# A change to a kernel

A Trainium2 kernel in Tile for eight cores. Each change is traced through the code before it is run; then its result is given, and at the end why.

## The inputs

From the reference program:

~~~python
kernel_name = 'mk_recurrent_d1_jaxref_r4_8e75fa'
~~~

The reference program's inputs, by name, type and shape, before any split over the cores:

~~~text
L0_attn_x: bfloat16 [8, 1024, 256]
L0_attn_Wq: bfloat16 [256, 256]
L0_attn_Wk: bfloat16 [256, 256]
L0_attn_Wv: bfloat16 [256, 256]
L0_attn_Wo: bfloat16 [256, 256]
L0_attn_rel_emb: bfloat16 [32, 16]
L0_ffn_router_weight: bfloat16 [8, 256]
L0_ffn_gate_up_proj: bfloat16 [8, 512, 256]
L0_ffn_down_proj: bfloat16 [8, 256, 256]
~~~

## The kernel

This version passes the check below. Lines that stand in the diff are not repeated here, as marked.

~~~python
import numpy as np
import ml_dtypes
from math import log
import concourse.bass as bass
# ... lines 5 to 16 stand in the diff
    return {
        "L0_attn_x": (MESH, None, None),
        "L0_ffn_gate_up_proj": (MESH, None, None),
        "L0_ffn_down_proj": (MESH, None, None),
    }
def _rope_table():
    inv = 1.0 / 10000.0 ** (np.arange(0, HD, 2, dtype=np.float32) / HD)
    fr = np.outer(np.arange(S, dtype=np.float32), inv)
    emb = np.concatenate([fr, fr], -1)
    blk = np.concatenate([np.cos(emb).T, np.sin(emb).T], 0)
    return np.tile(blk, (4, 1)).astype(np.float32)
def _buckets():
    rp = np.arange(256)
    large = 16 + (np.log(np.maximum(rp.astype(np.float32), 1.0) / np.float32(16)) / np.float32(log(8)) * np.float32(16)).astype(np.int32)
    return np.where(rp < 16, rp, np.minimum(large, 31))
def _bias_onehot():
    b = _buckets()
    o = np.zeros((33, 384), np.float32)
    for j in range(383):
        d = j - 127
        if d < 0:
            o[32, j] = 1.0
        else:
            o[b[d], j] += 1.0
            o[31, j] -= 1.0
    return o
# ... lines 43 to 85 stand in the diff
        VA = kp.tile([128, NT, H, 17], BF, name="VA")
        EB = kp.tile([128, H, 256], BF, name="EB")
        wall = kp.tile([128, 8, 1536], BF, name="wall")
# ... lines 89 to 274 stand in the diff
~~~

## The check

Each version is built for the chip and then run in the instruction-level simulator with its race detector on. The run must end, and the outputs must be finite and agree with the reference within bounds. A version can fail by a data race, a semaphore race, a deadlock, NaN or inf, wrong values, a read of memory that it has not written, or a refusal by the build. The simulator fills memory that was never written with NaN and refuses most reads of bytes that still belong to an earlier tile. Tile gives a tile its slot at its first write; tiles of one tag take their slots in the order in which the code first writes them, while other ready work may be reordered; a deadlock over slots is found when the kernel is built.

## Change 1, to the kernel above

~~~diff
--- before.py
+++ after.py
@@ -5,12 +5,16 @@
 from concourse import mybir
 F32 = mybir.dt.float32
 BF = mybir.dt.bfloat16
+I32 = mybir.dt.int32
+U32 = mybir.dt.uint32
 ACT = mybir.ActivationFunctionType
 ALU = mybir.AluOpType
 AX = mybir.AxisListType
 BFN = ml_dtypes.bfloat16
 S, D, H, HD, E, F = 1024, 256, 16, 16, 8, 256
 NT = S // 128
+NSL = 23
+RW = 260
 MESH = ("core_a", "core_b", "hbm")
 GROUP = [list(range(8))]
 def input_shard_spec():
@@ -43,43 +47,79 @@
 def _dupsum():
     r = np.arange(128)
     return ((r[:, None] // 32 == r[None] // 32) & (r[:, None] % 16 == r[None] % 16)).astype(np.float32)
+def _bf_consts():
+    i = np.eye(128, dtype=np.float32)
+    u = np.triu(np.ones((128, 128), np.float32), 1)
+    return np.concatenate([i, i[::-1], _dupsum(), u, np.ones((128, 128), np.float32)], 1).astype(BFN)
+def _row_ids():
+    t = np.arange(NT)[None, :, None] * 128 + np.arange(128)[:, None, None]
+    return (t + 1024 * np.arange(2)[None, None, :]).astype(np.int32)
+def _small_consts():
+    e = np.arange(8, dtype=np.float32)
+    t = np.arange(24, dtype=np.float32)
+    return np.tile(np.concatenate([e, t])[None], (128, 1)).astype(np.float32)
 def kernel(tc, ins, outs):
     nc = tc.nc
     x = ins["L0_attn_x"]
     out = outs[0]
-    c_id = nc.inline_tensor(np.eye(128, dtype=np.float32).astype(BFN), name="c_ident")
-    c_flip = nc.inline_tensor(np.eye(128, dtype=np.float32)[::-1].astype(BFN), name="c_flip")
+    c_bf = nc.inline_tensor(_bf_consts(), name="c_bf")
     c_rope = nc.inline_tensor(_rope_table(), name="c_rope")
     c_oh = nc.inline_tensor(_bias_onehot().astype(BFN), name="c_bias_onehot")
-    c_dup = nc.inline_tensor(_dupsum().astype(BFN), name="c_dupsum")
+    c_rid = nc.inline_tensor(_row_ids().reshape(128, 16), name="c_rid")
+    c_sm = nc.inline_tensor(_small_consts(), name="c_small")
     eb_dram = nc.dram_tensor("eb_scratch", [16, 384], BF)
-    with tc.sbuf_pool(name="const", bufs=1) as cp, tc.sbuf_pool(name="keep", bufs=1) as kp:
+    xg_d = nc.dram_tensor("xg_scratch", [NSL * 128, RW], BF)
+    y_d = nc.dram_tensor("y_scratch", [2 * S, D], BF)
+    with (
+        tc.sbuf_pool(name="const", bufs=1) as cp,
+        tc.sbuf_pool(name="keep", bufs=1) as kp,
+        tc.sbuf_pool(name="tmp", bufs=2) as tp,
+        tc.psum_pool(name="psS", bufs=2) as pS,
+        tc.psum_pool(name="psA", bufs=1) as pA,
+        tc.psum_pool(name="psM", bufs=3) as pM,
+    ):
+        def misc(dt=F32):
+            t = pM.tile([128, 512], F32, tag="m")
+            return t if dt == F32 else t[:].bitcast(BF)
         xb = kp.tile([128, NT, D], BF, name="xb")
-        nc.sync.dma_start(out=xb[:], in_=x[0].rearrange("(t p) d -> p t d", p=128))
-        ident = cp.tile([128, 128], BF, name="ident")
-        nc.scalar.dma_start(out=ident[:], in_=c_id[:, :])
-        flip = cp.tile([128, 128], BF, name="flip")
-        nc.scalar.dma_start(out=flip[:], in_=c_flip[:, :])
+        xr = x[0].rearrange("(t p) d -> p t d", p=128)
+        nc.sync.dma_start(out=xb[:, 0:4, :], in_=xr[:, 0:4, :])
+        nc.scalar.dma_start(out=xb[:, 4:8, :], in_=xr[:, 4:8, :])
+        cbf = cp.tile([128, 640], BF, name="cbf")
+        nc.sync.dma_start(out=cbf[:], in_=c_bf[:, :])
+        ident, flip, dup, utri, ones = (cbf[:, i * 128:(i + 1) * 128] for i in range(5))
         wraw = {}
         for nm in ("Wq", "Wk", "Wv", "Wo"):
-            w = cp.tile([128, 2, D], BF, name="w_" + nm)
-            (nc.scalar if nm in ("Wq", "Wv") else nc.sync).dma_start(out=w[:], in_=ins["L0_attn_" + nm][:, :].rearrange("(b p) n -> p b n", p=128))
-            wraw[nm] = w
+            wraw[nm] = cp.tile([128, 2, D], BF, name="w_" + nm)
+        def loadw(eng, nm):
+            eng.dma_start(out=wraw[nm][:], in_=ins["L0_attn_" + nm][:, :].rearrange("(b p) n -> p b n", p=128))
+        gu = cp.tile([128, 4, D], BF, name="gu")
+        nc.sync.dma_start(out=gu[:], in_=ins["L0_ffn_gate_up_proj"][0].rearrange("(b p) d -> p b d", p=128))
+        dn = cp.tile([128, 2, F], BF, name="dn")
+        nc.scalar.dma_start(out=dn[:], in_=ins["L0_ffn_down_proj"][0].rearrange("(b p) d -> p b d", p=128))
+        rw = cp.tile([E, D], BF, name="rw")
+        nc.scalar.dma_start(out=rw[:], in_=ins["L0_ffn_router_weight"][:, :])
+        loadw(nc.sync, "Wq")
+        loadw(nc.scalar, "Wk")
         rope = cp.tile([128, S], F32, name="rope")
         nc.sync.dma_start(out=rope[:], in_=c_rope[:, :])
-        dup = cp.tile([128, 128], BF, name="dup")
-        nc.scalar.dma_start(out=dup[:], in_=c_dup[:, :])
         oh = cp.tile([33, 384], BF, name="oh")
         nc.scalar.dma_start(out=oh[:], in_=c_oh[:, :])
         rel = cp.tile([33, H], BF, name="rel")
         nc.vector.memset(rel[:], -30000.0)
         nc.scalar.dma_start(out=rel[0:32, :], in_=ins["L0_attn_rel_emb"][:, :])
-        rw = cp.tile([E, D], BF, name="rw")
-        nc.scalar.dma_start(out=rw[:], in_=ins["L0_ffn_router_weight"][:, :])
-        gu = cp.tile([128, 4, D], BF, name="gu")
-        nc.sync.dma_start(out=gu[:], in_=ins["L0_ffn_gate_up_proj"][0].rearrange("(b p) d -> p b d", p=128))
-        dn = cp.tile([128, 2, F], BF, name="dn")
-        nc.sync.dma_start(out=dn[:], in_=ins["L0_ffn_down_proj"][0].rearrange("(b p) d -> p b d", p=128))
+        loadw(nc.sync, "Wv")
+        sm = cp.tile([128, 32], F32, name="sm")
+        nc.sync.dma_start(out=sm[:], in_=c_sm[:, :])
+        xn = kp.tile([128, NT, 2, RW], BF, name="xn")
+        rid = cp.tile([128, 16], I32, name="rid")
+        nc.sync.dma_start(out=rid[:], in_=c_rid[:, :])
+        loadw(nc.sync, "Wo")
+        fill = kp.tile([128, NSL, RW], BF, name="fill")
+        nc.gpsimd.memset(fill[:], 2.0)
+        nc.scalar.dma_start(out=xg_d[:, :].rearrange("(s p) d -> p s d", p=128), in_=fill[:])
+        for t in range(NT):
+            nc.gpsimd.tensor_copy(xn[:, t, :, 256:258].bitcast(I32), rid[:, 2 * t:2 * t + 2].unsqueeze(2))
         xnT = kp.tile([128, 2, S], BF, name="xnT")
         QT = [kp.tile([128, S], BF, name="QT%d" % g) for g in range(4)]
         KT = [kp.tile([128, S], BF, name="KT%d" % g) for g in range(4)]
@@ -89,186 +129,258 @@
         G = kp.tile([128, NT, D], F32, name="G")
         ctx = kp.tile([128, NT, D], BF, name="ctx")
         ymine = kp.tile([128, NT, D], BF, name="ymine")
-        with tc.psum_pool(name="ps1", bufs=2) as pp, tc.sbuf_pool(name="tmp1", bufs=2) as tp:
-            wmine = kp.tile([128, 1536], BF, name="wmine")
-            for db in range(2):
-                pt = pp.tile([128, 512], BF, tag="ptw")
-                for fb in range(4):
-                    nc.tensor.transpose(pt[:, fb * 128:(fb + 1) * 128], gu[:, fb, db * 128:(db + 1) * 128], ident[:])
-                nc.vector.tensor_copy(wmine[:, db * 512:(db + 1) * 512], pt[:])
-            pt = pp.tile([128, 512], BF, tag="ptw")
-            for fb in range(2):
-                for hb in range(2):
-                    nc.tensor.transpose(pt[:, fb * 256 + hb * 128: fb * 256 + hb * 128 + 128], dn[:, hb, fb * 128:(fb + 1) * 128], ident[:])
-            nc.vector.tensor_copy(wmine[:, 1024:1536], pt[:])
-            with tc.collective(replica_groups=GROUP, shared_outs=[wall[:]], sems=1) as cc:
-                (recv,) = cc.sems
-                cc.remote_dma_broadcast_einops(wall[:], wmine[:], remote_sem=recv, repeat="R p f -> S p R f")
-                cc.wait_inc(recv, 16, acquire=[wall[:]])
-            pb = pp.tile([128, 512], F32, tag="pa")
-            nc.tensor.matmul(pb[0:16, 0:384], lhsT=rel[:], rhs=oh[:], start=True, stop=True)
-            eb0 = tp.tile([16, 384], BF, name="eb0")
-            nc.scalar.activation(eb0[:], pb[0:16, 0:384], ACT.Exp)
-            nc.sync.dma_start(out=eb_dram[:, :], in_=eb0[:])
-            ebr = tp.tile([128, H, 256], BF, name="ebr", bufs=1)
-            nc.sync.dma_start(out=ebr[:], in_=bass.AP(eb_dram, 0, [[1, 128], [384, 16], [1, 256]]))
-            for h in range(0, H, 2):
-                pe = pp.tile([128, 512], F32, tag="pa")
-                nc.tensor.matmul(pe[:], lhsT=flip[:], rhs=ebr[:, h:h + 2, :].rearrange("p h c -> p (h c)"), start=True, stop=True)
-                nc.vector.tensor_copy(EB[:, h:h + 2, :].rearrange("p h c -> p (h c)"), pe[:])
-            st = tp.tile([128, NT, 6], F32, name="st")
-            mv = tp.tile([128, NT, 2], F32, name="mv")
-            for t in range(NT):
+        st = tp.tile([128, NT, 6], F32, name="st", bufs=1)
+        mv = tp.tile([128, NT, 2], F32, name="mv", bufs=1)
+        ve = tp.tile([128, NT], F32, name="ve", bufs=1)
+        mh = tp.tile([128, NT], F32, name="mh", bufs=1)
+        rstd = tp.tile([128, NT], F32, name="rstd", bufs=1)
+        nc.gpsimd.memset(mh[:], -0.5)
+        for hf in range(2):
+            ts = slice(4 * hf, 4 * hf + 4)
+            for t in range(4 * hf, 4 * hf + 4):
                 nc.vector.bn_stats(st[:, t, :], xb[:, t, :])
                 nc.vector.bn_aggr(mv[:, t, :], st[:, t, :])
-            ve = tp.tile([128, NT], F32, name="ve")
-            nc.vector.tensor_scalar(ve[:], mv[:, :, 1], 1e-5, None, ALU.add)
-            mh = tp.tile([128, NT], F32, name="mh")
-            nc.gpsimd.memset(mh[:], -0.5)
-            rstd = tp.tile([128, NT], F32, name="rstd")
-            nc.gpsimd.tensor_tensor(rstd[:], ve[:], mh[:], ALU.pow)
-            xn = tp.tile([128, NT, D], BF, name="xn")
+            nc.vector.tensor_scalar(ve[:, ts], mv[:, ts, 1], 1e-5, None, ALU.add)
+            nc.gpsimd.tensor_tensor(rstd[:, ts], ve[:, ts], mh[:, ts], ALU.pow)
+            for t in range(4 * hf, 4 * hf + 4):
+                nc.vector.tensor_scalar(xn[:, t, 0, 0:256], xb[:, t, :], mv[:, t, 0:1], rstd[:, t:t + 1], ALU.subtract, ALU.mult)
+                nc.gpsimd.tensor_copy(xn[:, t, 1, 0:256], xn[:, t, 0, 0:256])
+            for db in range(2):
+                px = misc(BF)
+                for i in range(4):
+                    nc.tensor.transpose(px[:, i * 128:(i + 1) * 128], xn[:, 4 * hf + i, 0, db * 128:(db + 1) * 128], ident)
+                nc.vector.tensor_copy(xnT[:, db, hf * 512:hf * 512 + 512], px[:, 0:512])
+        prt = misc(BF)
+        rwT = tp.tile([128, 2, E], BF, name="rwT", bufs=1)
+        for b in range(2):
+            nc.tensor.transpose(prt[:, b * 8:b * 8 + 8], rw[:, b * 128:(b + 1) * 128], ident[0:8, 0:8])
+        nc.vector.tensor_copy(rwT[:], prt[:, 0:16].rearrange("p (b e) -> p b e", b=2))
+        plg = misc()
+        for t in range(NT):
+            for b in range(2):
+                nc.tensor.matmul(plg[:, t * 8:t * 8 + 8], lhsT=xnT[:, b, t * 128:(t + 1) * 128], rhs=rwT[:, b, :], start=b == 0, stop=b == 1)
+        r1 = lambda shape, dt, nm: tp.tile(shape, dt, name=nm, bufs=1)
+        lg = r1([128, NT, E], F32, "lg")
+        nc.vector.tensor_copy(lg[:], plg[:, 0:64].rearrange("p (t e) -> p t e", t=NT))
+        srt = r1([128, NT, 8], F32, "srt")
+        ix = r1([128, NT, 8], U32, "ix")
+        for t in range(NT):
+            nc.vector.max(srt[:, t, :], lg[:, t, :])
+            nc.vector.max_index(ix[:, t, :], srt[:, t, :], lg[:, t, :])
+        ixf = r1([128, NT, 2], F32, "ixf")
+        nc.vector.tensor_copy(ixf[:], ix[:, :, 0:2])
+        pick = r1([128, NT, 2, E], BF, "pick")
+        nc.vector.tensor_tensor(pick[:].rearrange("p t k e -> p (t k) e"), ixf[:].rearrange("p t k -> p (t k)").unsqueeze(2).to_broadcast([128, 16, 8]),
+                                sm[:, 0:8].unsqueeze(1).to_broadcast([128, 16, 8]), ALU.is_equal)
+        both = r1([128, NT, E], BF, "both")
+        nc.vector.tensor_tensor(both[:], pick[:, :, 0, :], pick[:, :, 1, :], ALU.add)
+        prk = misc()
+        rk = prk[:, 0:72].rearrange("p (t e) -> p t e", e=8)
+        nc.tensor.matmul(rk[:, 0:8, :], lhsT=utri, rhs=both[:], start=True, stop=False, skip_group_check=True)
+        for t in range(NT):
+            nc.tensor.matmul(rk[:, t + 1:9, :], lhsT=ones, rhs=both[:, t, :].unsqueeze(1).to_broadcast([128, 8 - t, E]), start=False, stop=t == NT - 1, skip_group_check=True)
+        ni = r1([128, E], I32, "ni")
+        nc.vector.tensor_scalar(ni[:], rk[:, 8, :], 127.0, None, ALU.add)
+        ns = r1([128, E], I32, "ns")
+        nc.vector.tensor_scalar(ns[:], ni[:], 7, None, ALU.logical_shift_right)
+        nf = r1([128, E], F32, "nf")
+        nc.vector.tensor_copy(nf[:], ns[:])
+        one8 = r1([128, E], F32, "one8")
+        nc.gpsimd.memset(one8[:], 1.0)
+        end = r1([128, E], F32, "end")
+        nc.vector.tensor_tensor_scan(end[:], one8[:], nf[:], 0.0, ALU.mult, ALU.add)
+        beg = r1([128, E], F32, "beg")
+        nc.vector.tensor_tensor(beg[:], end[:], nf[:], ALU.subtract)
+        nc.vector.tensor_scalar(beg[:], beg[:], 128.0, None, ALU.mult)
+        slot = r1([128, NT, E], F32, "slot")
+        nc.vector.tensor_tensor(slot[:], rk[:, 0:8, :], beg[:].unsqueeze(1).to_broadcast([128, NT, E]), ALU.add)
+        sel = r1([128, NT, 2, E], F32, "sel")
+        nc.vector.tensor_tensor(sel[:], pick[:], slot[:].unsqueeze(2).to_broadcast([128, NT, 2, E]), ALU.mult)
+        sid = r1([128, NT, 2], F32, "sid")
+        nc.vector.tensor_reduce(sid[:], sel[:], AX.X, ALU.add)
+        sidx = r1([128, 16], U32, "sidx")
+        nc.vector.tensor_copy(sidx[:], sid[:].rearrange("p t k -> p (t k)"))
+        scat = []
+        for t in range(NT):
+            for k in range(2):
+                i = nc.gpsimd.indirect_dma_start(
+                    out=xg_d[:, :], out_offset=bass.IndirectOffsetOnAxis(ap=sidx[:, 2 * t + k:2 * t + k + 1], axis=0),
+                    in_=xn[:, t, k, :], in_offset=None)
+                for p in scat:
+                    tc.declare_no_dep(i.ins, p.ins, reason="slots are distinct")
+                scat.append(i)
+        cmpt = r1([128, 24, E], F32, "cmpt")
+        nc.vector.tensor_tensor(cmpt[:], end[:].unsqueeze(1).to_broadcast([128, 24, E]), sm[:, 8:32].unsqueeze(2).to_broadcast([128, 24, E]), ALU.is_le)
+        etf = r1([128, 24], F32, "etf")
+        nc.vector.tensor_reduce(etf[:], cmpt[:], AX.X, ALU.add)
+        eti = r1([128, 24], I32, "eti")
+        nc.vector.tensor_scalar(eti[:], etf[:], 7.0, None, ALU.min)
+        dd = r1([128, NT], F32, "dd")
+        nc.vector.tensor_tensor(dd[:], srt[:, :, 1], srt[:, :, 0], ALU.subtract)
+        ee = r1([128, NT], F32, "ee")
+        nc.scalar.activation(ee[:], dd[:], ACT.Exp)
+        wden = r1([128, NT], F32, "wden")
+        nc.vector.tensor_scalar(wden[:], ee[:], 2.0, 2.0, ALU.mult, ALU.add)
+        w1 = kp.tile([128, NT], F32, name="w1")
+        nc.vector.reciprocal(w1[:], wden[:])
+        w2 = kp.tile([128, NT], F32, name="w2")
+        nc.vector.tensor_tensor(w2[:], w1[:], ee[:], ALU.mult)
+        wmine = kp.tile([128, 1536], BF, name="wmine")
+        for db in range(2):
+            pt = misc(BF)
+            for fb in range(4):
+                nc.tensor.transpose(pt[:, fb * 128:(fb + 1) * 128], gu[:, fb, db * 128:(db + 1) * 128], ident)
+            nc.scalar.copy(wmine[:, db * 512:(db + 1) * 512], pt[:, 0:512])
+        pt = misc(BF)
+        for fb in range(2):
+            for hb in range(2):
+                nc.tensor.transpose(pt[:, fb * 256 + hb * 128: fb * 256 + hb * 128 + 128], dn[:, hb, fb * 128:(fb + 1) * 128], ident)
+        nc.scalar.copy(wmine[:, 1024:1536], pt[:, 0:512])
+        with tc.collective(replica_groups=GROUP, shared_outs=[wall[:]], sems=1) as cc:
+            (recv,) = cc.sems
+            cc.remote_dma_broadcast_einops(wall[:], wmine[:], remote_sem=recv, repeat="R p f -> S p R f")
+            cc.wait_inc(recv, 16, acquire=[wall[:]])
+        pb = misc()
+        nc.tensor.matmul(pb[0:16, 0:384], lhsT=rel[:], rhs=oh[:], start=True, stop=True)
+        eb0 = tp.tile([16, 384], BF, name="eb0", bufs=1)
+        nc.scalar.activation(eb0[:], pb[0:16, 0:384], ACT.Exp)
+        nc.sync.dma_start(out=eb_dram[:, :], in_=eb0[:])
+        ebr = tp.tile([128, H, 256], BF, name="ebr", bufs=1)
+        nc.sync.dma_start(out=ebr[:], in_=bass.AP(eb_dram, 0, [[1, 128], [384, 16], [1, 256]]))
+        def padded(nm):
+            wp = cp.tile([128, 2, H, 4, 8], BF, name="p_" + nm)
+            wv = wraw[nm][:].rearrange("p b (h u e) -> p b h u e", h=H, u=2)
+            for b in range(2):
+                nc.gpsimd.tensor_copy(wp[:, b, :, 0:2, :], wv[:, b])
+                nc.gpsimd.tensor_scalar(wp[:, b, :, 2, :], wv[:, b, :, 1, :], -1.0, 0.0, ALU.mult, ALU.add)
+                nc.gpsimd.tensor_copy(wp[:, b, :, 3, :], wv[:, b, :, 0, :])
+            return wp[:].rearrange("p b h u e -> p b (h u e)")
+        wqp, wkp = padded("Wq"), padded("Wk")
+        nc.gpsimd.memset(VA[:, :, :, 16:17], 1.0)
+        def qk(g, n):
+            sl = slice(n * 512, n * 512 + 512)
+            pq = misc()
+            for b in range(2):
+                nc.tensor.matmul(pq[:], lhsT=wqp[:, b, g * 128:(g + 1) * 128], rhs=xnT[:, b, sl], start=b == 0, stop=b == 1)
+            nc.vector.scalar_tensor_tensor(QT[g][:, sl], pq[:], 0.25, rope[:, sl], ALU.mult, ALU.mult)
+            pk = misc()
+            for b in range(2):
+                nc.tensor.matmul(pk[:], lhsT=wkp[:, b, g * 128:(g + 1) * 128], rhs=xnT[:, b, sl], start=b == 0, stop=b == 1)
+            ka = tp.tile([128, 512], BF, name="ka")
+            nc.vector.tensor_tensor(ka[:], pk[:], rope[:, sl], ALU.mult)
+            pd = misc()
+            nc.tensor.matmul(pd[:], lhsT=dup, rhs=ka[:], start=True, stop=True)
+            nc.scalar.copy(KT[g][:, sl], pd[:])
+        def vproj(t):
+            pv = misc()
+            for b in range(2):
+                nc.tensor.matmul(pv[:, 0:256], lhsT=xnT[:, b, t * 128:(t + 1) * 128], rhs=wraw["Wv"][:, b, :], start=b == 0, stop=b == 1)
+            nc.scalar.copy(VA[:, t, :, 0:16], pv[:, 0:256].rearrange("p (h e) -> p h e", h=H))
+        for n in range(2):
+            for t in range(4 * n, 4 * n + 4):
+                vproj(t)
+            for g in range(4):
+                qk(g, n)
+        for h in range(0, H, 2):
+            pe = misc()
+            nc.tensor.matmul(pe[:], lhsT=flip, rhs=ebr[:, h:h + 2, :].rearrange("p h c -> p (h c)"), start=True, stop=True)
+            nc.vector.tensor_copy(EB[:, h:h + 2, :].rearrange("p h c -> p (h c)"), pe[:])
+        yscat = []
+        with tc.high_priority(offset=0):
+            for pr in range(12):
+                nn = min(2, NSL - 2 * pr)
+                xgs = tp.tile([128, 2, RW], BF, tag="xgs", bufs=3)
+                nc.sync.dma_start(out=xgs[:, 0:nn, :], in_=xg_d[256 * pr:256 * pr + 128 * nn, :].rearrange("(s p) d -> p s d", p=128))
+                pt = misc(BF)
+                for i in range(nn):
+                    for db in range(2):
+                        nc.tensor.transpose(pt[:, (2 * i + db) * 128:(2 * i + db) * 128 + 128], xgs[:, i, db * 128:(db + 1) * 128], ident)
+                xgT = tp.tile([128, 4, 128], BF, tag="xgT", bufs=2)
+                nc.vector.tensor_copy(xgT[:, 0:2 * nn, :], pt[:, 0:256 * nn].rearrange("p (i q) -> p i q", q=128))
+                py = misc()
+                ysb = tp.tile([128, 2, D], BF, tag="ysb", bufs=3)
+                for i in range(nn):
+                    ti = 2 * pr + i
+                    wst = tp.tile([128, 1536], BF, tag="wst", bufs=3)
+                    er = nc.sync.value_load(eti[0:1, ti:ti + 1], min_val=0, max_val=7)
+                    nc.sync.dma_start(out=wst[:], in_=wall[:, bass.ds(er, 1), :].rearrange("p o f -> p (o f)"))
+                    pg = misc()
+                    for fb in range(4):
+                        for b in range(2):
+                            nc.tensor.matmul(pg[:, fb * 128:(fb + 1) * 128], lhsT=wst[:, b * 512 + fb * 128: b * 512 + fb * 128 + 128], rhs=xgT[:, 2 * i + b, :], start=b == 0, stop=b == 1)
+                    th = tp.tile([128, 256], BF, tag="th", bufs=2)
+                    nc.scalar.activation(th[:], pg[:, 0:256], ACT.Tanh, scale=0.5)
+                    ga = tp.tile([128, 256], F32, tag="ga", bufs=2)
+                    nc.vector.scalar_tensor_tensor(ga[:], th[:], 1.0, pg[:, 0:256], ALU.add, ALU.mult)
+                    hT = tp.tile([128, 2, 128], BF, tag="hT", bufs=2)
+                    nc.vector.tensor_tensor(hT[:].rearrange("p b q -> p (b q)"), ga[:], pg[:, 256:512], ALU.mult)
+                    for fb in range(2):
+                        nc.tensor.matmul(py[:, 256 * i:256 * i + 256], lhsT=hT[:, fb, :], rhs=wst[:, 1024 + fb * 256:1024 + fb * 256 + 256], start=fb == 0, stop=fb == 1)
+                nc.vector.tensor_copy(ysb[:, 0:nn, :], py[:, 0:256 * nn].rearrange("p (i d) -> p i d", i=nn))
+                for i in range(nn):
+                    w = nc.gpsimd.indirect_dma_start(
+                        out=y_d[:, :], out_offset=bass.IndirectOffsetOnAxis(ap=xgs[:, i, 256:258].bitcast(U32), axis=0),
+                        in_=ysb[:, i, :], in_offset=None, bounds_check=2 * S - 1, oob_is_err=False)
+                    for p in yscat:
+                        tc.declare_no_dep(w.ins, p.ins, reason="rows are distinct")
+                    yscat.append(w)
+            yy = kp.tile([128, 2, NT, D], BF, name="yy")
+            for k in range(2):
+                nc.sync.dma_start(out=yy[:, k], in_=y_d[k * S:(k + 1) * S, :].rearrange("(t p) d -> p t d", p=128))
             for t in range(NT):
-                nc.vector.tensor_scalar(xn[:, t, :], xb[:, t, :], mv[:, t, 0:1], rstd[:, t:t + 1], ALU.subtract, ALU.mult)
-            for db in range(2):
-                px = pp.tile([128, S], BF, tag="px")
-                for t in range(NT):
-                    nc.tensor.transpose(px[:, t * 128:(t + 1) * 128], xn[:, t, db * 128:(db + 1) * 128], ident[:])
-                nc.vector.tensor_copy(xnT[:, db, :], px[:])
-            def padded(nm):
-                wp = cp.tile([128, 2, H, 4, 8], BF, name="p_" + nm)
-                wv = wraw[nm][:].rearrange("p b (h u e) -> p b h u e", h=H, u=2)
+                z1 = tp.tile([128, D], F32, tag="z1")
+                nc.vector.tensor_scalar(z1[:], yy[:, 0, t, :], w1[:, t:t + 1], None, ALU.mult)
+                z = tp.tile([128, D], F32, tag="z")
+                nc.vector.scalar_tensor_tensor(z[:], yy[:, 1, t, :], w2[:, t:t + 1], z1[:], ALU.mult, ALU.add)
+                tz = tp.tile([128, D], F32, tag="tz")
+                nc.scalar.activation(tz[:], z[:], ACT.Tanh, scale=0.5)
+                nc.vector.scalar_tensor_tensor(G[:, t, :], tz[:], 1.0, z[:], ALU.add, ALU.mult)
+        for qb in (1, 0):
+            for g in range(4):
+                acc = pA.tile([128, 4, 4, 17], F32, tag="acc")
+                first = True
+                for kt in range(4 * qb + 4):
+                    q0 = max(kt * 128, qb * 512)
+                    w = qb * 512 + 512 - q0
+                    c0 = q0 - kt * 128
+                    for pr in range(2):
+                        s = pS.tile([128, 2, 512], F32, tag="s")
+                        for jj in range(2):
+                            j = pr * 2 + jj
+                            nc.tensor.matmul(s[:, jj, 0:w], lhsT=KT[g][32 * j:32 * j + 32, kt * 128:(kt + 1) * 128], rhs=QT[g][32 * j:32 * j + 32, q0:q0 + w], start=True, stop=True)
+                        P = tp.tile([128, 2, 512], BF, tag="P", bufs=6)
+                        nc.scalar.activation(P[:, :, 0:w], s[:, :, 0:w], ACT.Exp)
+                        if c0 < 256:
+                            nw = min(256 - c0, w)
+                            h0 = 4 * g + 2 * pr
+                            nc.vector.tensor_tensor(P[:, :, 0:nw], P[:, :, 0:nw], EB[:, h0:h0 + 2, c0:c0 + nw], ALU.mult)
+                        for jj in range(2):
+                            j = pr * 2 + jj
+                            for qt in range(4):
+                                qa = qb * 512 + qt * 128
+                                if qa < q0:
+                                    continue
+                                nc.tensor.matmul(acc[:, qt, j, :], lhsT=P[:, jj, qa - q0: qa - q0 + 128], rhs=VA[:, kt, 4 * g + j, :], start=first, stop=(kt == qb * 4 + qt), skip_group_check=True)
+                                first = False
+                rec = tp.tile([128, 4, 4], F32, tag="rec")
+                nc.vector.reciprocal(rec[:], acc[:, :, :, 16])
+                nc.vector.tensor_tensor(ctx[:, 4 * qb:4 * qb + 4, 64 * g:64 * g + 64].rearrange("p t (j e) -> p t j e", j=4), acc[:, :, :, 0:16], rec[:].unsqueeze(3).to_broadcast([128, 4, 4, 16]), ALU.mult)
+            for qt in range(4):
+                t = qb * 4 + qt
+                pcb = misc(BF)
                 for b in range(2):
-                    nc.gpsimd.tensor_copy(wp[:, b, :, 0:2, :], wv[:, b])
-                    nc.gpsimd.tensor_scalar(wp[:, b, :, 2, :], wv[:, b, :, 1, :], -1.0, 0.0, ALU.mult, ALU.add)
-                    nc.gpsimd.tensor_copy(wp[:, b, :, 3, :], wv[:, b, :, 0, :])
-                return wp[:].rearrange("p b h u e -> p b (h u e)")
-            wqp, wkp = padded("Wq"), padded("Wk")
-            for g in range(4):
-                for n in range(2):
-                    sl = slice(n * 512, n * 512 + 512)
-                    pq = pp.tile([128, 512], F32, tag="pa")
-                    for b in range(2):
-                        nc.tensor.matmul(pq[:], lhsT=wqp[:, b, g * 128:(g + 1) * 128], rhs=xnT[:, b, sl], start=b == 0, stop=b == 1)
-                    nc.vector.scalar_tensor_tensor(QT[g][:, sl], pq[:], 0.25, rope[:, sl], ALU.mult, ALU.mult)
-                    pk = pp.tile([128, 512], F32, tag="pa")
-                    for b in range(2):
-                        nc.tensor.matmul(pk[:], lhsT=wkp[:, b, g * 128:(g + 1) * 128], rhs=xnT[:, b, sl], start=b == 0, stop=b == 1)
-                    ka = tp.tile([128, 512], BF, name="ka")
-                    nc.vector.tensor_tensor(ka[:], pk[:], rope[:, sl], ALU.mult)
-                    pd = pp.tile([128, 512], F32, tag="pd")
-                    nc.tensor.matmul(pd[:], lhsT=dup[:], rhs=ka[:], start=True, stop=True)
-                    nc.scalar.copy(KT[g][:, sl], pd[:])
-            nc.gpsimd.memset(VA[:, :, :, 16:17], 1.0)
-            for t in range(NT):
-                pv = pp.tile([128, 512], F32, tag="pa")
+                    nc.tensor.transpose(pcb[:, b * 128:(b + 1) * 128], ctx[:, t, b * 128:(b + 1) * 128], ident)
+                cT = tp.tile([128, 2, 128], BF, tag="cT")
+                nc.vector.tensor_copy(cT[:], pcb[:, 0:256].rearrange("p (b q) -> p b q", b=2))
+                ps = misc()
                 for b in range(2):
-                    nc.tensor.matmul(pv[:, 0:256], lhsT=xnT[:, b, t * 128:(t + 1) * 128], rhs=wraw["Wv"][:, b, :], start=b == 0, stop=b == 1)
-                nc.scalar.copy(VA[:, t, :, 0:16], pv[:, 0:256].rearrange("p (h e) -> p h e", h=H))
-            prt = pp.tile([128, 512], BF, tag="ptw")
-            rwT = tp.tile([128, 2, E], BF, name="rwT")
-            for b in range(2):
-                nc.tensor.transpose(prt[:, b * 8:b * 8 + 8], rw[:, b * 128:(b + 1) * 128], ident[0:8, 0:8])
-            nc.vector.tensor_copy(rwT[:], prt[:, 0:16].rearrange("p (b e) -> p b e", b=2))
-            plg = pp.tile([128, 512], F32, tag="pa")
-            for t in range(NT):
-                for b in range(2):
-                    nc.tensor.matmul(plg[:, t * 8:t * 8 + 8], lhsT=xnT[:, b, t * 128:(t + 1) * 128], rhs=rwT[:, b, :], start=b == 0, stop=b == 1)
-            lg = tp.tile([128, NT, E], F32, name="lg")
-            nc.vector.tensor_copy(lg[:], plg[:, 0:64].rearrange("p (t e) -> p t e", t=NT))
-            srt = tp.tile([128, NT, 8], F32, name="srt")
-            for t in range(NT):
-                nc.vector.max(srt[:, t, :], lg[:, t, :])
-            mk = tp.tile([128, NT, E], F32, name="mk")
-            nc.vector.tensor_tensor(mk[:], lg[:], srt[:, :, 1:2].to_broadcast([128, NT, E]), ALU.is_ge)
-            dl = tp.tile([128, NT, E], F32, name="dl")
-            nc.vector.tensor_tensor(dl[:], lg[:], srt[:, :, 0:1].to_broadcast([128, NT, E]), ALU.subtract)
-            ex = tp.tile([128, NT, E], F32, name="ex")
-            nc.scalar.activation(ex[:], dl[:], ACT.Exp)
-            wun = tp.tile([128, NT, E], F32, name="wun")
-            nc.vector.tensor_tensor(wun[:], ex[:], mk[:], ALU.mult)
-            sm = tp.tile([128, NT], F32, name="sm")
-            nc.vector.tensor_reduce(sm[:], wun[:], AX.X, ALU.add)
-            rs = tp.tile([128, NT], F32, name="rs")
-            nc.vector.reciprocal(rs[:], sm[:])
-            wgt = kp.tile([128, NT, E], F32, name="wgt")
-            nc.vector.tensor_tensor(wgt[:], wun[:], rs[:].unsqueeze(2).to_broadcast([128, NT, E]), ALU.mult)
-        with tc.psum_pool(name="ps2", bufs=2) as pp, tc.sbuf_pool(name="tmp2", bufs=3) as tp:
-            for tb in range(2):
-                sl = slice(tb * 512, tb * 512 + 512)
-                for e in range(E):
-                    hT = tp.tile([128, 2, 512], BF, tag="hT")
-                    for fb in range(2):
-                        pg = pp.tile([128, 512], F32, tag="pg")
-                        pu = pp.tile([128, 512], F32, tag="pu")
-                        for b in range(2):
-                            nc.tensor.matmul(pg[:], lhsT=wall[:, e, b * 512 + fb * 128: b * 512 + fb * 128 + 128], rhs=xnT[:, b, sl], start=b == 0, stop=b == 1)
-                        for b in range(2):
-                            nc.tensor.matmul(pu[:], lhsT=wall[:, e, b * 512 + 256 + fb * 128: b * 512 + 256 + fb * 128 + 128], rhs=xnT[:, b, sl], start=b == 0, stop=b == 1)
-                        sg = tp.tile([128, 512], F32, tag="sg")
-                        nc.scalar.activation(sg[:], pg[:], ACT.Silu)
-                        nc.vector.tensor_tensor(hT[:, fb, :], sg[:], pu[:], ALU.mult)
-                    for q in range(4):
-                        t = tb * 4 + q
-                        py = pp.tile([128, 256], F32, tag="py")
-                        for fb in range(2):
-                            nc.tensor.matmul(py[:], lhsT=hT[:, fb, q * 128:(q + 1) * 128], rhs=wall[:, e, 1024 + fb * 256: 1024 + fb * 256 + 256], start=fb == 0, stop=fb == 1)
-                        if e == 0:
-                            nc.vector.tensor_scalar(G[:, t, :], py[:], wgt[:, t, e:e + 1], None, ALU.mult)
-                        else:
-                            nc.vector.scalar_tensor_tensor(G[:, t, :], py[:], wgt[:, t, e:e + 1], G[:, t, :], ALU.mult, ALU.add)
-                for q in range(4):
-                    t = tb * 4 + q
-                    nc.scalar.activation(G[:, t, :], G[:, t, :], ACT.Silu)
-        with tc.psum_pool(name="ps3", bufs=1) as pp, tc.sbuf_pool(name="tmp3", bufs=3) as tp:
-            for qb in (0, 1):
-                for g in range(4):
-                    acc = pp.tile([128, 4, 4, 17], F32, tag="acc", bufs=1)
-                    first = True
-                    for kt in range(4 * qb + 4):
-                        q0 = max(kt * 128, qb * 512)
-                        w = qb * 512 + 512 - q0
-                        c0 = q0 - kt * 128
-                        for pr in range(2):
-                            s = pp.tile([128, 2, 512], F32, tag="s", bufs=3)
-                            for jj in range(2):
-                                j = pr * 2 + jj
-                                nc.tensor.matmul(s[:, jj, 0:w], lhsT=KT[g][32 * j:32 * j + 32, kt * 128:(kt + 1) * 128], rhs=QT[g][32 * j:32 * j + 32, q0:q0 + w], start=True, stop=True)
-                            P = tp.tile([128, 2, 512], BF, tag="P", bufs=4)
-                            nc.scalar.activation(P[:, :, 0:w], s[:, :, 0:w], ACT.Exp)
-                            if c0 < 256:
-                                nw = min(256 - c0, w)
-                                h0 = 4 * g + 2 * pr
-                                nc.vector.tensor_tensor(P[:, :, 0:nw], P[:, :, 0:nw], EB[:, h0:h0 + 2, c0:c0 + nw], ALU.mult)
-                            for jj in range(2):
-                                j = pr * 2 + jj
-                                for qt in range(4):
-                                    qa = qb * 512 + qt * 128
-                                    if qa < q0:
-                                        continue
-                                    nc.tensor.matmul(acc[:, qt, j, :], lhsT=P[:, jj, qa - q0: qa - q0 + 128], rhs=VA[:, kt, 4 * g + j, :], start=first, stop=(kt == qb * 4 + qt), skip_group_check=True)
-                                    first = False
-                    rec = tp.tile([128, 4, 4], F32, tag="rec")
-                    nc.vector.reciprocal(rec[:], acc[:, :, :, 16])
-                    nc.vector.tensor_tensor(ctx[:, 4 * qb:4 * qb + 4, 64 * g:64 * g + 64].rearrange("p t (j e) -> p t j e", j=4), acc[:, :, :, 0:16], rec[:].unsqueeze(3).to_broadcast([128, 4, 4, 16]), ALU.mult)
-                for qt in range(4):
-                    t = qb * 4 + qt
-                    pc = pp.tile([128, 512], F32, tag="misc", bufs=1)
-                    pcb = pc[:].bitcast(BF)
-                    for b in range(2):
-                        nc.tensor.transpose(pcb[:, b * 128:(b + 1) * 128], ctx[:, t, b * 128:(b + 1) * 128], ident[:])
-                    cT = tp.tile([128, 2, 128], BF, tag="cT")
-                    nc.vector.tensor_copy(cT[:], pcb[:, 0:256].rearrange("p (b q) -> p b q", b=2))
-                    ps = pp.tile([128, 512], F32, tag="misc", bufs=1)
-                    for b in range(2):
-                        nc.tensor.matmul(ps[:, 0:256], lhsT=cT[:, b, :], rhs=wraw["Wo"][:, b, :], start=b == 0, stop=b == 1)
-                    sg = tp.tile([128, 256], F32, tag="sgf")
-                    nc.vector.tensor_tensor(sg[:], ps[:, 0:256], G[:, t, :], ALU.mult)
-                    nc.vector.tensor_tensor(ymine[:, t, :], sg[:], xb[:, t, :], ALU.add)
-        with tc.sbuf_pool(name="fin", bufs=1) as fp:
-            yall = fp.tile([128, 8, NT * D], BF, name="yall")
-            with tc.collective(replica_groups=GROUP, shared_outs=[yall[:]], sems=1) as cc:
-                (recv,) = cc.sems
-                cc.remote_dma_broadcast_einops(yall[:], ymine[:].rearrange("p t d -> p (t d)"), remote_sem=recv, repeat="R p f -> S p R f")
-                cc.wait_inc(recv, 16, acquire=[yall[:]])
-            nc.sync.dma_start(out=out[:, :, :].rearrange("r (t p) d -> p r t d", p=128), in_=yall[:].rearrange("p r (t d) -> p r t d", t=NT))
+                    nc.tensor.matmul(ps[:, 0:256], lhsT=cT[:, b, :], rhs=wraw["Wo"][:, b, :], start=b == 0, stop=b == 1)
+                sg = tp.tile([128, 256], F32, tag="sgf")
+                nc.vector.scalar_tensor_tensor(sg[:], ps[:, 0:256], 0.5, G[:, t, :], ALU.mult, ALU.mult)
+                nc.vector.tensor_tensor(ymine[:, t, :], sg[:], xb[:, t, :], ALU.add)
+        yall = kp.tile([128, 8, NT * D], BF, name="yall")
+        with tc.collective(replica_groups=GROUP, shared_outs=[yall[:]], sems=1) as cc:
+            (recv,) = cc.sems
+            cc.remote_dma_broadcast_einops(yall[:], ymine[:].rearrange("p t d -> p (t d)"), remote_sem=recv, repeat="R p f -> S p R f")
+            cc.wait_inc(recv, 16, acquire=[yall[:]])
+        nc.sync.dma_start(out=out[:, :, :].rearrange("r (t p) d -> p r t d", p=128), in_=yall[:].rearrange("p r (t d) -> p r t d", t=NT))
~~~

### Trace

1. The diff, hunk by hunk.
 - Header: dtypes I32 and U32, `NSL = 23`, `RW = 260`.
 - Constants: `_bf_consts` packs identity, flip, dup, strict upper triangle and ones. `_row_ids` and `_small_consts` are new.
 - Pools: `const`, `keep`, `tmp`, `psS`, `psA` and `psM` now open together and close together. The staged pools `tmp1`, `tmp2`, `tmp3` and `fin` are gone.
 - DRAM scratch `xg_d` [2944, 260] and `y_d` [2048, 256].
 - SBUF `xn` with a row-id field at columns 256:258, and `fill`.
 - Router: top-2, ranks by matmul, slots, 16 scatters into `xg_d`.
 - Expert loop: 12 pairs over 23 slot tiles, register-indexed weight copies, scatters into `y_d`, gated sum into `G`.
 - Attention: `qb` order (1, 0), tags `s`, `acc`, `P`. `yall` moves into `keep`.

2. PSUM. `s` is [128, 2, 512] F32, two banks, times 2 = 4. `acc` is 4·4·17·4 = 1088 bytes, one bank. `m` is one bank times 3. The total is 8 of 8 banks, so it fits.

3. Do held `m` slots deadlock? In a pair, `pt` is read by the copy into `xgT` before `py` is first written. `pg` of i = 0 is written before `py`'s first matmul, and `pg` of i = 1 is written while `py` is live. At most `py` plus one or two `pg` are needed, which is three slots. `pd` in `qk` needs only `ka`, from `pk`. No cycle appears.

4. Ranks. The first rank matmul is `lhsT=utri, rhs=both[:], start=True` over `rk[:, 0:8, :]`; trip t then adds ones over columns t+1..8. Trip 0 touches 1..8, where column 8 was not written before. The opening flag cleared the bank's bits, so by the Trainium skill's PSUM page column 8 is overwritten first and then added to. Trip 7 touches column 8 alone. Column 8 thus holds the totals. These are integers of at most 1024, exact in F32.

5. Slots. Two picks times 1024 tokens give 2048 rows over 8 experts; rounding each up to 128 gives at most 16 + 7 = 23 tiles, matching `NSL`. `ni` is count + 127, shifted right by 7 is the tile count. `end` is its running sum, `beg` the start in rows. Distinct ranks inside an expert give distinct rows, so `declare_no_dep` between scatters holds. `eti` counts experts with `end <= t`, capped at 7.

6. Unfilled rows. `fill` is bf16 2.0, so the id field reads 0x40004000, far above `2 * S - 1`; with `oob_is_err=False` the row is dropped. Each id t·128 + p + 1024·k occurs once, so every `y_d` row is written. The dependency from `fill`'s DMA to the first scatter is not removed by the declarations, which name only earlier scatters.

7. Who writes all of `xn`? Columns 0:256 come from `tensor_scalar` and `tensor_copy`, and 256:258 from `rid`. Columns 258:260 have no writer, yet `in_=xn[:, t, k, :]` carries all 260 into `xg_d`, then into `xgs`. Do they reach arithmetic? The transposes read `db * 128:(db + 1) * 128`, at most column 255, and the offsets read 256:258. The output is not affected, but the scatter itself does read eight or so unwritten bytes' worth per pair of rows: four bytes in each row. This stands as a run-time fault, if the build ends.

8. Gating. `th = tanh(g/2)`, so `(th+1)*g*u` is twice silu times u. `wden = 2 + 2·ee` halves it again. `G` is twice silu(z), and 0.5 enters at `sg`. The scales agree.

9. Space, `const`, bytes per partition: cbf 1280, four raw weights 4096, gu 2048, dn 1024, rw 512, rope 4096, oh 768, rel 32, sm 128, rid 64, two padded weights 2·2048 = 4096. Sum 18,144.

10. Space, `keep`: xb 4096, xn 8320, fill 23·520 = 11,960, xnT 4096, QT 8192, KT 8192, VA 4352, EB 8192, wall 24,576, G 8192, ctx 4096, ymine 4096, w1 and w2 64, wmine 3072, yy 8192, yall 8·2048·2 = 32,768. Sum 142,456.

11. Space, `tmp`, single slots: statistics and rwT 384, lg, srt and ix 768, ixf, pick and both 448, six [128, 8] tiles 192, slot and sel 768, sid and sidx 128, cmpt 768, etf and eti 192, dd, ee and wden 96, eb0 768, ebr 8192. Sum 12,704.

12. Space, `tmp`, rotating: ka 2048, xgs 3·1040 = 3120, xgT 2048, ysb 3072, wst 3·3072 = 9216, th 1024, ga 2048, hT 1024, z1, z and tz 6144, P 6·2048 = 12,288, rec 128, cT 1024, sgf 2048. Sum 45,232. Total: 18,144 + 142,456 + 12,704 + 45,232 = 218,536 bytes, before padding.

13. Against the limit: the Trainium skill's SBUF page gives 224 KiB active less 16 KiB of descriptor scratch, about 208 KiB or 212,992 bytes. The sum is 5,544 bytes above. Does any pool close early? All sit in one `with`, and `yall` comes from `kp`, the pool that also holds `fill`, `wall` and `QT`. Could `yall` take freed bytes? Each named tile has its own slot in a one-buffer pool, and nothing in the code shares tags with it. The removed `fin` pool opened only after the staged pools had closed, which had given `yall` their space.

14. Forecast: the space sum is met first, at build, and does not depend on schedule; the unwritten columns of step 7 come second, at run time. The remaining doubt is how strictly the scratch is reserved, though the kernel uses GpSimd scatters, which need it. A refusal for lack of SBUF is expected.

Verdict before the run: the build refuses it (chance of passing: 27 in 100).

### Result

The version was refused by the build.

~~~text
ValueError: Not enough space for pool "tmp" with 56.625 kb per partition, max_allocated=0 in MemoryType.SB. There was 51 kb per partition left
Pool allocated at kernel.py:99
~~~

## Trying a fix

Steps 9 to 13 found this: pool "tmp" needs 56.625 kb, 51 kb is left, so 5.625 kb is missing. `fill` holds 23 equal rows; one row repeated by the DMA frees about 11 kb and keeps every buffer count. Step 7's columns 258:260 need a writer too.

~~~diff
--- before.py
+++ after.py
@@ -116,7 +116,8 @@
         nc.sync.dma_start(out=rid[:], in_=c_rid[:, :])
         loadw(nc.sync, "Wo")
-        fill = kp.tile([128, NSL, RW], BF, name="fill")
+        nc.gpsimd.memset(xn[:, :, :, 258:260], 0.0)
+        fill = kp.tile([128, 1, RW], BF, name="fill")
         nc.gpsimd.memset(fill[:], 2.0)
-        nc.scalar.dma_start(out=xg_d[:, :].rearrange("(s p) d -> p s d", p=128), in_=fill[:])
+        nc.scalar.dma_start(out=xg_d[:, :].rearrange("(s p) d -> p s d", p=128), in_=fill[:].to_broadcast([128, NSL, RW]))
         for t in range(NT):
             nc.gpsimd.tensor_copy(xn[:, t, :, 256:258].bitcast(I32), rid[:, 2 * t:2 * t + 2].unsqueeze(2))
~~~

`fill` shrinks from 11,960 to 520 bytes per partition, so about 62 kb is left for the 56.625 kb of `tmp`. The source repeats while each row of `xg_d` is still written once, and the memset completes every scattered row. The new risk is a DMA source with a zero step in its middle dimension. Faults that the refusal hid, in the scatters' ordering or the slots of tag `m`, weigh more. Chance of passing: 72 in 100.

The patched version passed the check.

The run confirms that the patched version builds and passes the check; it was not run on a chip. The patch cures the fault: `xg_d` still gets 2.0 in every row, and no overlap or part of the change is given up. The two edits were not tested apart, so the need for `nc.gpsimd.memset(xn[:, :, :, 258:260], 0.0)` is not proven. Setting `RW = 258` is another place to mend the unwritten columns.

## Why change 1 failed

The deciding rule, that a pool must fit in what the pools open beside it leave, comes from the message; the sizes come from the code. In the kernel before the change, the staged pools closed before `fin` opened, so `yall` could take their space. In change 1 `const`, `keep` and `tmp` stay open together, and `keep` holds both `yall` and the new `fill`, so `tmp` gets only what they leave.

On a chip. The build refuses this version, so no program exists and nothing reaches a chip.

The trace in hindsight. Steps 9 to 13 decided it, and they hold. The `tmp` sum of 57,936 bytes differs from the message's 57,984 by 48: each of the three `xgs` slots grows from 1040 to 1056 when padded to 32 bytes. The sum in step 13 is 5,544 bytes over, and the message's gap of 5.625 kb is 5,760; besides the 48 and 8 bytes of padding in `fill`, 160 bytes are not accounted for. The 51 kb left agrees roughly with the usable size of step 13, so the doubt in step 14 about the scratch is settled.

The second fault, in step 7, is real in the code: columns 258:260 of `xn` have no writer, while the scatter reads all 260. The refusal came first, so no run showed it, and the patched version writes them.

To carry over. When a change merges staged pools into pools that stay open together, add every tile's per-partition bytes, with its buffer count and padding, against about 208 KiB. Check also that a widened row has a writer for each column that a DMA carries.
